# A change to a kernel

A Trainium2 kernel in Tile for eight cores. Each change is traced through the code before it is run; then its result is given, and at the end why.

## The inputs

From the reference program:

~~~python
kernel_name = 'mk_seq_postln_d1_jaxref_r2_3c4de4'
_drawn_inputs = setup_float32
def setup_float32(seed: int=0):
    np.random.seed(seed)
    _w = jnp.asarray
    def _L0_attn_setup():
        import jax, jax.numpy as jnp
        import numpy as np
        B, S, D_IN, D_H = (8, 1024, 512, 512)
        LR = 0.01
        key = jax.random.key(0)
        ks = jax.random.split(key, 6)
        return {'in_seq': jax.random.normal(ks[0], (B, S, D_IN), jnp.float32), 'theta_K': jax.random.normal(ks[1], (D_H, D_IN), jnp.float32) * 0.02, 'theta_V': jax.random.normal(ks[2], (D_H, D_IN), jnp.float32) * 0.02, 'theta_Q': jax.random.normal(ks[3], (D_H, D_IN), jnp.float32) * 0.02, 'W0': jax.random.normal(ks[4], (D_H, D_H), jnp.float32) * 0.02, 'b0': jnp.zeros((D_H,), jnp.float32)}
    _L0_attn_in = _L0_attn_setup()
    def _L0_ffn_setup():
        import jax, jax.numpy as jnp
        import numpy as np
        E = 8
        K = 2
        key = jax.random.key(0)
        ks = jax.random.split(key, 8)
        B, T, d = (4, 1024, 512)
        h = 4 * d // E
        s = 0.02
        X = jax.random.normal(ks[0], (B, T, d), jnp.float32)
        routing_W = jax.random.normal(ks[1], (E, d), jnp.float32) * s
        expert_bias = jnp.zeros((E,), jnp.float32)
        sW1 = jax.random.normal(ks[2], (d, h), jnp.float32) * s
        sb1 = jnp.zeros((h,), jnp.float32)
        sW2 = jax.random.normal(ks[3], (h, d), jnp.float32) * s
        sb2 = jnp.zeros((d,), jnp.float32)
        rW1 = jax.random.normal(ks[4], (E, d, h), jnp.float32) * s
        rb1 = jnp.zeros((E, h), jnp.float32)
        rW2 = jax.random.normal(ks[5], (E, h, d), jnp.float32) * s
        rb2 = jnp.zeros((E, d), jnp.float32)
        return dict(X=X, routing_W=routing_W, expert_bias=expert_bias, sW1=sW1, sb1=sb1, sW2=sW2, sb2=sb2, rW1=rW1, rb1=rb1, rW2=rW2, rb2=rb2)
    _L0_ffn_in = _L0_ffn_setup()
    _d = {'L0_attn_in_seq': _L0_attn_in['in_seq'], 'L0_attn_theta_K': _L0_attn_in['theta_K'], 'L0_attn_theta_V': _L0_attn_in['theta_V'], 'L0_attn_theta_Q': _L0_attn_in['theta_Q'], 'L0_attn_W0': _L0_attn_in['W0'], 'L0_attn_b0': _L0_attn_in['b0'], 'L0_ffn_routing_W': _L0_ffn_in['routing_W'], 'L0_ffn_expert_bias': _L0_ffn_in['expert_bias'], 'L0_ffn_sW1': _L0_ffn_in['sW1'], 'L0_ffn_sb1': _L0_ffn_in['sb1'], 'L0_ffn_sW2': _L0_ffn_in['sW2'], 'L0_ffn_sb2': _L0_ffn_in['sb2'], 'L0_ffn_rW1': _L0_ffn_in['rW1'], 'L0_ffn_rb1': _L0_ffn_in['rb1'], 'L0_ffn_rW2': _L0_ffn_in['rW2'], 'L0_ffn_rb2': _L0_ffn_in['rb2']}
    _x0 = _d['L0_attn_in_seq']
    _d['L0_attn_in_seq'] = jax.random.normal(jax.random.fold_in(jax.random.key(0), 1), (2, 4096, 512), dtype=_x0.dtype)
    del _x0
    return _d
def setup_float32(seed=0):
    import zlib
    import numpy as np
    out = dict(_drawn_inputs(seed))
    spreads = {'L0_attn_b0': (0.0, 0.1),
     'L0_ffn_expert_bias': (0.0, 0.1),
     'L0_ffn_sb1': (0.0, 0.506),
     'L0_ffn_sb2': (0.0, 0.1),
     'L0_ffn_rb1': (0.0, 0.324),
     'L0_ffn_rb2': (0.0, 0.1)}
    factors = {'L0_attn_theta_K': 3.154, 'L0_attn_theta_V': 3.217}
    for name, (base, spread) in spreads.items():
        noise = np.random.default_rng([zlib.crc32(name.encode()), seed]).standard_normal(out[name].shape)
        drawn = base * np.exp(spread * noise) if base else spread * noise
        out[name] = jnp.asarray(drawn.astype(out[name].dtype))
    for name, factor in factors.items():
        out[name] = (out[name] * factor).astype(out[name].dtype)
    return out
def setup_inputs():
    return {k: jnp.asarray(v).astype(jnp.bfloat16) for k, v in setup_float32(0).items()}
~~~

## The kernel

This version passes the check below. Parts that the changes do not touch are left out, as marked.

~~~python
import concourse.bass as bass
import concourse.tile as tile
from concourse import mybir
from concourse.libnrt import PhysicalAddress, get_dma_mask_from_physical, logical_to_physical_core_id
BF = mybir.dt.bfloat16
F32 = mybir.dt.float32
U32 = mybir.dt.uint32
I32 = mybir.dt.int32
ALU = mybir.AluOpType
ACT = mybir.ActivationFunctionType
P = 128
NB = 8
T = NB * P
D = 512
KC = 4
H = 256
E = 8
BETA = 0.01 * 2.0 / D
EPS = 1e-5
NA = 6
TB = T - NA * P
NT_ = (2 * NA * P + E * (P - 1)) // P
GROUPS = [list(range(8))]
SF = KC * 513 + 8
AF = 2 * KC * P + P
def input_shard_spec():
    seg = ("core_b", "hbm")
    return {
        "L0_attn_in_seq": ("core_a", seg, None),
        "L0_attn_theta_V": (seg, None),
        "L0_attn_W0": (seg, None),
        "L0_attn_b0": (seg,),
    }
NARM = 512
def _target(arm, rank):
    lg = arm.logical - arm.logical % 8 + rank
    ph = logical_to_physical_core_id(lg, arm.node_id_4, trn_type="TRN2")
    return ph, PhysicalAddress.from_phys(ph, node_id=arm.node_id_4)
def _engines(arm, ph):
    return [e for e in range(16) if get_dma_mask_from_physical(arm.pa.phys, ph) >> e & 1]
def _mask(engines):
    return sum(1 << e for e in engines)
def kernel(tc, ins, outs):
    nc = tc.nc
    out = outs[0]
    mm = nc.tensor.matmul
    x_in = ins["L0_attn_in_seq"]
    NPIECE = 8
    BP = NB // NPIECE
    res_out = [nc.dram_tensor("res_all%d" % q, [7, BP, P, D], BF) for q in range(NPIECE)]
    import contextlib
    from collections import deque
    load = {"A": 0.0, "D": 0.0}
    def evac(dst, src, scale=None, bias=None, eng=None, us=0.5):
        if eng is None:
            eng = "A" if load["A"] <= load["D"] else "D"
        load[eng] += us * (1.0 if eng == "A" else 1.3)
        if eng == "A":
            if scale is None:
                nc.scalar.copy(dst, src)
            else:
                nc.scalar.activation(dst, src, ACT.Copy, scale=scale, bias=bias or 0.0)
        else:
            if scale is None:
                nc.vector.tensor_copy(dst, src)
            elif bias is None:
                nc.vector.tensor_scalar(dst, src, scale, None, op0=ALU.mult)
            else:
                nc.vector.tensor_scalar(dst, src, scale, bias, op0=ALU.mult, op1=ALU.add)
    class Filler:
        def __init__(self):
            self.q = deque()
        def add(self, name, gen):
            self.q.append((name, gen))
        def run(self, us):
            while self.q and us > 0:
                try:
                    us -= next(self.q[0][1])
                except StopIteration:
                    self.q.popleft()
        def need(self, name):
            while any(n == name for n, _ in self.q):
                self.run(0.01)
        def settle(self):
            if self.q:
                for _ in self.q[0][1]:
                    pass
                self.q.popleft()
        def drain(self):
            while self.q:
                self.run(1.0)
    fill = Filler()
    es = contextlib.ExitStack()
    with es:
        const = es.enter_context(tc.tile_pool(name="const", bufs=1))
        ps = es.enter_context(tc.tile_pool(name="ps", bufs=5, space=bass.MemoryType.PSUM))
        fil_p = tc.tile_pool(name="psf", bufs=3, space=bass.MemoryType.PSUM)
        psf = [fil_p.__enter__()]
        man = es.enter_context(contextlib.ExitStack())
        man.enter_context(tc.manual_schedule(engines={mybir.EngineType.PE}))
        def pst(shape=(P, 512), dt=F32):
            return ps.tile(list(shape), dt, name="acc", tag="acc")
        def psfill(shape=(P, 512), dt=F32):
            if psf[0] is None:
                return pst(shape, dt)
            return psf[0].tile(list(shape), dt, name="fil", tag="fil")
        xh = const.tile([P, NB, D + 1], BF, name="xh")
        x2 = const.tile([P, NB, D], BF, name="x2")
        x2T = const.tile([P, KC, T], BF, name="x2T")
        W1 = const.tile([P, 9, KC, H], BF, name="W1")
        W2 = const.tile([P, 9, 2, D], BF, name="W2")
        b1 = const.tile([P, 18], F32, name="b1")
        b2 = const.tile([16, D], BF, name="b2")
        rWT = const.tile([P, KC, E], BF, name="rWT")
        eb = const.tile([1, E], BF, name="eb")
        ident = const.tile([P, P], BF, name="ident")
        ones = const.tile([P, P], BF, name="ones")
        sAll = const.tile([P, 4, SF], BF, name="sAll")
        rcv = const.tile([P, 4, AF], BF, name="rcv")
        cc = es.enter_context(tc.collective(
            replica_groups=GROUPS, sems=2 + NPIECE,
            shared_outs=[sAll[:], rcv[:]] + [r[:, :, :, :] for r in res_out]))
        def to_group(dst_of, src_of, sem):
            for arm in tc.SwitchCoreId([mybir.EngineType.Pool], n=NARM):
                rank = arm.logical % 8
                for c in range(4):
                    ph, pa = _target(arm, rank - rank % 4 + c)
                    cc.remote_dma(dst_of(rank % 4), src_of(c), remote_sem=sem, pid=pa.pnc, routing_id=pa.rid,
                                  dma_engine_mask=_mask(_engines(arm, ph)))
        wk = es.enter_context(tc.tile_pool(name="wk", bufs=2))
        at = tc.tile_pool(name="attn", bufs=1)
        ap_ = at.__enter__()
        thK = ap_.tile([P, KC, D], BF, name="thK")
        thQ = ap_.tile([P, KC, D], BF, name="thQ")
        thV = ap_.tile([P, D], BF, name="thV")
        W0 = ap_.tile([P, D], BF, name="W0")
        b0 = ap_.tile([1, P], BF, name="b0")
        x2d = nc.dram_tensor("x2d", [NA * P, D], BF)
        triU = const.tile([P, P], BF, name="triU")
        iotaR = const.tile([P, P], F32, name="iotaR")
        iotaP = const.tile([P, 1], F32, name="iotaP")
        iota8 = const.tile([P, E], F32, name="iota8")
        iotaT = const.tile([P, NT_], F32, name="iotaT")
        i128k = const.tile([P, E, 8], F32, name="i128k")
        ltri8 = const.tile([P, E, E], F32, name="ltri8")
        blkc = const.tile([P, 2 * NA], F32, name="blkc")
        epsc = const.tile([P, 1], F32, name="epsc")
        rb1 = const.tile([P, 2 * P], BF, name="rb1")
        nhalf = const.tile([P, 1], F32, name="nhalf")
        nc.gpsimd.memset(nhalf[:], -0.5)
        xv = x_in[0].rearrange("(n p) d -> p n d", p=P)
        def ld_x(eng, i):
            eng.dma_start(out=xh[:, i, 0:D], in_=xv[:, i, :])
        ld_x(nc.sync, 0)
        nc.scalar.dma_start(out=thK[:], in_=ins["L0_attn_theta_K"][:, :].rearrange("(c p) d -> p c d", p=P))
        for i in range(1, NB):
            ld_x(nc.sync, i)
        nc.scalar.dma_start(out=W0[:], in_=ins["L0_attn_W0"][:, :])
        nc.scalar.dma_start(out=thV[:], in_=ins["L0_attn_theta_V"][:, :])
        nc.scalar.dma_start(out=b0[:], in_=ins["L0_attn_b0"][None, :])
        nc.sync.dma_start(out=thQ[:], in_=ins["L0_attn_theta_Q"][:, :].rearrange("(c p) d -> p c d", p=P))
        nc.sync.dma_start(out=W1[:, 0:8], in_=ins["L0_ffn_rW1"][:, :, :].rearrange("e (c p) h -> p e c h", p=P))
        nc.sync.dma_start(out=W1[:, 8], in_=ins["L0_ffn_sW1"][:, :].rearrange("(c p) h -> p c h", p=P))
        nc.sync.dma_start(out=W2[:, 0:8], in_=ins["L0_ffn_rW2"][:, :, :].rearrange("e (c p) d -> p e c d", p=P))
        nc.sync.dma_start(out=W2[:, 8], in_=ins["L0_ffn_sW2"][:, :].rearrange("(c p) d -> p c d", p=P))
        nc.sync.dma_start(out=b2[0:8, :], in_=ins["L0_ffn_rb2"][:, :])
        nc.sync.dma_start(out=b2[8:9, :], in_=ins["L0_ffn_sb2"][None, :])
        nc.sync.dma_start(out=eb[:], in_=ins["L0_ffn_expert_bias"][None, :])
        nc.gpsimd.memset(ones[:], 1.0)
        nc.gpsimd.memset(xh[:, :, D:D + 1], 1.0)
        nc.gpsimd.affine_select(out=ident[:], in_=ones[:], pattern=[[-1, P]], compare_op=ALU.is_equal,
                                fill=0.0, base=0, channel_multiplier=1)
        maskS = ap_.tile([P, 4, P], F32, name="maskS")
        maskP = ap_.tile([P, P], F32, name="maskP")
        nc.gpsimd.memset(maskS[:], -BETA)
        nc.gpsimd.memset(maskP[:], BETA)
        nc.gpsimd.affine_select(out=maskS[:], in_=maskS[:], pattern=[[0, 4], [1, P]], compare_op=ALU.is_gt,
                                fill=0.0, base=0, channel_multiplier=-1)
        nc.gpsimd.affine_select(out=maskP[:], in_=maskP[:], pattern=[[1, P]], compare_op=ALU.is_ge,
                                fill=0.0, base=0, channel_multiplier=-1)
        def transpose_to(dst, srcs):
            t = pst((P, len(srcs), P), BF)
            for k, s in enumerate(srcs):
                nc.tensor.transpose(t[:, k, :], s, ident[:])
            evac(dst, t[:], us=0.35)
        def transpose_fill(dst, srcs):
            t = psfill((P, len(srcs), P), BF)
            for k, s in enumerate(srcs):
                nc.tensor.transpose(t[:, k, :], s, ident[:])
                if k < len(srcs) - 1:
                    yield 0.07
            evac(dst, t[:], us=0.35)
            yield 0.07
        xT = ap_.tile([P, KC, T], BF, name="xT", tag="xT")
        thKT = ap_.tile([P, KC, D], BF, name="thKT", tag="thT")
# ... lines 196 to 200 left out
        KT = ap_.tile([P, KC, T], BF, name="KT", tag="KT")
        Kh = ap_.tile([P, NB, D + 1], BF, name="Kh", tag="Kh")
# ... lines 203 to 210 left out
        ident4 = ap_.tile([P, 4, P], BF, name="ident4")
        nident = ap_.tile([P, P], BF, name="nident")
# ... lines 213 to 215 left out
        AT = ap_.tile([P, 20 * P], BF, name="AT")
        PT = ap_.tile([P, 20 * P], BF, name="PT")
        QT = ap_.tile([P, KC, T], BF, name="QT")
        thQT = ap_.tile([P, KC, D], BF, name="thQT", tag="thT")
        Zx = ap_.tile([P, NB, D + 1], BF, name="Zx")
        wcol = ap_.tile([P, NB], F32, name="wcol")
        w0T = ap_.tile([P, KC, P], BF, name="w0T")
        R1 = ap_.tile([P, KC, D + 1], BF, name="R1")
        scb = ap_.tile([P, D + 1], BF, name="scb")
        s1h = ap_.tile([P, KC], F32, name="s1h")
        nbeta = ap_.tile([P, P], BF, name="nbeta")
        nc.gpsimd.memset(nbeta[:], BETA)
        identB = ap_.tile([P, P], BF, name="identB")
        nc.gpsimd.tensor_scalar(identB[:], ident[:], 1.0 / BETA, None, op0=ALU.mult)
        def tri(t, j, t0, w):
            h, b = j // 4, j % 4
            o = (10 * h + 4 * b - b * (b - 1) // 2) * P + t0 - j * P
            return t[:, o:o + w]
        inv_p = tc.tile_pool(name="inv", bufs=2)
        inv = inv_p.__enter__()
        def f_off(dst, lT, rT, scale, j, t0, w):
            a = psfill((P, w))
            for k in range(KC):
                mm(a[:], lhsT=lT[:, k, j * P:(j + 1) * P], rhs=rT[:, k, t0:t0 + w], start=(k == 0), stop=(k == KC - 1))
                if k < KC - 1:
                    yield 0.25 * w / 512
            evac(tri(dst, j, t0, w), a[:], scale, scale, us=0.45 * w / 512 + 0.05)
            yield 0.25 * w / 512
        def offs(name, dst, lT, rT, scale):
            for j in range(NB):
                t0, t1 = (j + 1) * P, 512 * (j // 4 + 1)
                if t0 < t1:
                    fill.add("%s%d" % (name, j), f_off(dst, lT, rT, scale, j, t0, t1 - t0))
        def f_qt(n, m):
            a = psfill()
            for k in range(KC):
                mm(a[:], lhsT=thQT[:, k, m * P:(m + 1) * P], rhs=xT[:, k, n * 512:(n + 1) * 512],
                   start=(k == 0), stop=(k == KC - 1))
                if k < KC - 1:
                    yield 0.25
            evac(QT[:, m, n * 512:(n + 1) * 512], a[:])
            yield 0.25
        def f_qdiag(j):
            t0 = j * P
            a = psfill((P, P))
            for k in range(KC):
                mm(a[:], lhsT=KT[:, k, t0:t0 + P], rhs=QT[:, k, t0:t0 + P], start=(k == 0), stop=(k == KC - 1))
                if k < KC - 1:
                    yield 0.07
            nc.vector.scalar_tensor_tensor(out=tri(PT, j, t0, P), in0=a[:], scalar=1.0, in1=maskP[:],
                                           op0=ALU.add, op1=ALU.mult)
            load["D"] += 0.25
            yield 0.07
        def f_pz(n, m):
            a = psfill()
            for s in range(4 * n, 4 * n + 4):
                o = s * P - n * 512
                mm(a[:, o:512], lhsT=Zx[:, s, m * P:(m + 1) * P], rhs=tri(PT, s, s * P, 512 - o),
                   start=(s == 4 * n), stop=(n == 0 and s == 3))
                if n == 1 or s < 3:
                    yield 0.25 * (512 - o) / 512
            if n == 1:
# ... lines 278 to 282 left out
                load["D"] += 0.65
            else:
                evac(PZT[:, m, 0:512], a[:])
            yield 0.1
# ... lines 287 to 300 left out
        nc.gpsimd.memset(rb1[:], 0.0)
        nc.sync.dma_start(out=rb1[0:8, :], in_=ins["L0_ffn_rb1"][:, :])
        def iota(t, pattern, base=0, cm=0):
            nc.gpsimd.iota(t, pattern=pattern, base=base, channel_multiplier=cm, allow_small_or_imprecise_dtypes=True)
        nc.gpsimd.affine_select(out=triU[:], in_=ones[:], pattern=[[1, P]], compare_op=ALU.is_gt, fill=0.0, base=0,
                                channel_multiplier=-1)
        iota(iotaR[:], [[1, P]])
        iota(iotaP[:], [[0, 1]], cm=1)
        iota(iota8[:], [[1, E]])
        iota(iotaT[:], [[1, NT_]])
        iota(i128k[:], [[0, E], [128, 8]])
        iota(blkc[:], [[0, 2], [1, NA]])
        nc.gpsimd.memset(ltri8[:], 1.0)
        nc.gpsimd.affine_select(out=ltri8[:], in_=ltri8[:], pattern=[[1, E], [-1, E]], compare_op=ALU.is_gt, fill=0.0, base=0,
                                channel_multiplier=0)
        nc.gpsimd.memset(epsc[:], EPS)
        b1r = inv.tile([18, P], BF, name="b1r", bufs=1)
        nc.sync.dma_start(out=b1r[0:16, :], in_=ins["L0_ffn_rb1"][:, :].rearrange("e (c p) -> (e c) p", p=P))
        nc.sync.dma_start(out=b1r[16:18, :], in_=ins["L0_ffn_sb1"][:].rearrange("(c p) -> c p", p=P))
        rWr = inv.tile([E, D], BF, name="rWr", bufs=1)
        nc.sync.dma_start(out=rWr[:], in_=ins["L0_ffn_routing_W"][:, :])
        def f_small():
            t = psfill((P, 18), BF)
            nc.tensor.transpose(t[:], b1r[:], ident[0:18, 0:18])
            nc.vector.tensor_copy(b1[:], t[:])
            yield 0.05
            t = psfill((P, KC, E), BF)
            for k in range(KC):
                nc.tensor.transpose(t[:, k, :], rWr[:, k * P:(k + 1) * P], ident[0:E, 0:E])
            nc.vector.tensor_copy(rWT[:], t[:])
            yield 0.1
# ... lines 332 to 345 left out
        NT = inv.tile([P, NB, P], BF, name="NT", tag="NT")
        Nn = inv.tile([P, NB, P], BF, name="Nn", tag="Nn")
        TT = inv.tile([P, NB, P], BF, name="TT", tag="TT")
# ... lines 349 to 362 left out
        for lev in range(6):
            NT2 = inv.tile([P, NB, P], BF, name="NT2", tag="NT")
            Nn2 = inv.tile([P, NB, P], BF, name="Nn2", tag="Nn")
            TT2 = inv.tile([P, NB, P], BF, name="TT2", tag="TT")
# ... lines 367 to 389 left out
        def z_pre(i):
            for h, (c0, c1) in enumerate(halves):
                a = accs[i, h] = pst((P, c1 - c0))
                if i >= 4:
                    for k in range(KC):
                        mm(a[:], lhsT=KT[:, k, i * P:(i + 1) * P], rhs=R1[:, k, c0:c1], start=(k == 0), stop=(i == 4 and k == KC - 1))
                        yield 0.13
                for j in range(4 * (i // 4), i - 1):
                    mm(a[:], lhsT=tri(AT, j, i * P, P), rhs=Zx[:, j, c0:c1], start=(j == 0), stop=False)
                    yield 0.13
# ... lines 400 to 417 left out
        xs = ap_.tile([P, 4, D + 1], F32, name="xs", tag="xs")
        for i in range(NB):
# ... lines 420 to 426 left out
            if i % 4:
                fill.need("kk%d" % (i - 1))
            pre = z_pre(i + 1) if i + 1 < NB and i + 1 != 4 else iter(())
            rs = []
            for h, (c0, c1) in enumerate(halves):
                if i == 0:
                    rs.append(xh[:, 0, c0:c1])
                    continue
                if i == 1:
# ... lines 436 to 439 left out
                r = inv.tile([P, 257], BF, name="r", tag="r", bufs=4)
                nc.vector.tensor_tensor(r[:, 0:c1 - c0], xh[:, i, c0:c1] if i < 4 else xs[:, i - 4, c0:c1], a[:], op=ALU.subtract)
                rs.append(r[:, 0:c1 - c0])
            def gap(us):
                for _ in range(8):
                    if us <= 0:
                        return
                    c = next(pre, None)
                    if c is None:
                        break
                    us -= c
                fill.run(us)
# ... lines 452 to 463 left out
        sS = ap_.tile([P, SF], BF, name="sS")
        nc.gpsimd.memset(sS[:, KC * 513:], 0.0)
        for c in range(KC):
            for (c0, c1) in halves:
# ... lines 468 to 470 left out
                for k in range(c0 // P, c0 // P + 2):
                    mm(a[:, k * P - c0:(k + 1) * P - c0], lhsT=R1[:, k, c * P:(c + 1) * P], rhs=identB[:], start=False,
                       stop=(c0 == 0 and k == 1))
                if c0:
                    for i in range(4):
                        mm(a[:, 256:257], lhsT=Zx[:, i, c * P:(c + 1) * P], rhs=ones[:, 0:1], start=False, stop=(i == 3))
                evac(sS[:, c * 513 + c0:c * 513 + c1], a[:], BETA, us=0.3)
            if c == 1:
                to_group(lambda r: sAll[:, r, 0:2 * 513], lambda c: sS[:, 0:2 * 513], cc.sems[0])
        a = pst((P, 8))
        for c in range(KC):
# ... lines 482 to 485 left out
        nc.vector.tensor_scalar(sS[:, KC * 513:KC * 513 + 5], a[:, 0:5], BETA, None, op0=ALU.mult)
        to_group(lambda r: sAll[:, r, 2 * 513:SF], lambda c: sS[:, 2 * 513:SF], cc.sems[0])
        cc.wait_inc(cc.sems[0], 128, acquire=[sAll[:]], expected_ns=5000)
        PZT = ap_.tile([P, KC, T], BF, name="PZT", tag="xs")
        for n in range(2):
# ... lines 491 to 498 left out
        st_p = tc.tile_pool(name="pstate", bufs=1, space=bass.MemoryType.PSUM)
        pss = st_p.__enter__()
        Ep = pss.tile([P, KC, P], F32, name="Ep")
        Wp = pss.tile([P, KC, P], F32, name="Wp")
        bp = pss.tile([P, P], F32, name="bp")
        nw0T = inv.tile([P, KC, P], BF, name="nw0T", bufs=1)
# ... lines 505 to 512 left out
        mm(bp[:], lhsT=ones[0:1, :], rhs=b0[:], start=True, stop=True)
        sMy = sAll
        snd = ap_.tile([P, 4, AF], BF, name="snd", tag="Kh")
        s1f = inv.tile([P, 3, 8], F32, name="s1f", bufs=1)
        Dg = inv.tile([P, 3, 5, P], BF, name="Dg", bufs=1)
        for j in range(4):
# ... lines 519 to 527 left out
            if j < 3:
# ... lines 529 to 532 left out
                Bn = inv.tile([P, KC, P], BF, name="Bn", tag="Bn")
                for h in range(2):
# ... lines 535 to 541 left out
                    if h == 0:
                        nc.scalar.activation(Bn[:, 0:2, :], a[:], ACT.Copy, scale=-1.0)
                    else:
                        nc.vector.tensor_scalar(Bn[:, 2:4, :], a[:], -1.0, None, op0=ALU.mult)
                for k in range(KC):
# ... lines 547 to 554 left out
                mm(Wp[:], lhsT=nident[:], rhs=Bn[:], start=False, stop=True, skip_group_check=True)
        to_group(lambda r: rcv[:, r, :], lambda c: snd[:, c, :], cc.sems[1])
        cc.wait_inc(cc.sems[1], 64, acquire=[rcv[:]], expected_ns=4500)
        st = rcv
        st_p.__exit__(None, None, None)
        fill.drain()
        xbs = [ap_.tile([P, 4, D], F32, name="xb%d" % h, tag=("xT", "KT")[h]) for h in range(2)]
        def resid(i):
            xb = xbs[i // 4][:, i % 4, :]
            xbv = xb.rearrange("p (c q) -> p c q", c=KC)
            if i in (0, 2):
                nc.vector.scalar_tensor_tensor(out=xbv, in0=st[:, :, 1024:1152], scalar=wcol[:, i:i + 1],
                                               in1=xh[:, i, 0:D].rearrange("p (c q) -> p c q", c=KC),
                                               op0=ALU.mult, op1=ALU.add)
            else:
                nc.scalar.activation(xbv, st[:, :, 1024:1152], ACT.Copy, scale=wcol[:, i:i + 1])
                nc.gpsimd.tensor_tensor(xb, xb, xh[:, i, 0:D], op=ALU.add)
        pman = tc.manual_schedule(engines={mybir.EngineType.Pool})
        pman.__enter__()
        for i in range(3):
            resid(i)
        def layernorm(dst, y):
            stt = wk.tile([P, 6], F32, name="stt", tag="stt", bufs=4)
            mv = wk.tile([P, 4], F32, name="mv", tag="mv", bufs=4)
            nc.vector.bn_stats(stt[:], y)
            nc.vector.bn_aggr(mv[:, 0:2], stt[:])
            nc.vector.tensor_scalar(mv[:, 1:2], mv[:, 1:2], EPS, None, op0=ALU.add)
            nc.vector.tensor_scalar(mv[:, 0:1], mv[:, 0:1], -1.0, None, op0=ALU.mult)
            nc.gpsimd.tensor_tensor(mv[:, 2:3], mv[:, 1:2], nhalf[:, 0:1], op=ALU.pow)
            nc.gpsimd.tensor_tensor(mv[:, 3:4], mv[:, 0:1], mv[:, 2:3], op=ALU.mult)
            nc.scalar.activation(dst, y, ACT.Identity, bias=mv[:, 3:4], scale=mv[:, 2:3])
        L = wk.tile([P, NB, E], F32, name="L", bufs=1)
        def attn_out(i):
# ... lines 588 to 593 left out
            y = wk.tile([P, D], F32, name="y", tag="y", bufs=3)
            nc.vector.tensor_tensor(y[:], a[:], xbs[i // 4][:, i % 4, :], op=ALU.add)
            layernorm(x2[:, i, :], y[:])
            if i < NA:
                nc.sync.dma_start(out=x2d[i * P:(i + 1) * P, :], in_=x2[:, i, :])
            if i + 3 < NB:
                resid(i + 3)
        def attn_T(i):
            transpose_to(x2T[:, :, i * P:(i + 1) * P], [x2[:, i, k * P:(k + 1) * P] for k in range(KC)])
# ... lines 603 to 609 left out
        psf[0] = es.enter_context(tc.tile_pool(name="psm", bufs=3, space=bass.MemoryType.PSUM))
        fp = es.enter_context(tc.tile_pool(name="ffn", bufs=1))
        gate = fp.tile([P, NB, E], F32, name="gate")
        mask12 = fp.tile([P, 2, NB, E], BF, name="mask12")
        M = fp.tile([P, NB, E], BF, name="M")
        I8 = fp.tile([P, NB, 8], U32, name="I8")
        F8 = fp.tile([P, NB, 8], F32, name="F8")
        m8 = fp.tile([P, NB, 8], F32, name="m8")
        cmb = fp.tile([P, NB, 16], BF, name="cmb")
        cT = fp.tile([16, T], BF, name="cT")
        cbc = fp.tile([P, E, TB], BF, name="cbc")
        res = fp.tile([P, NB, D], BF, name="res")
        nc.gpsimd.memset(cmb[:], 0.0)
        nc.gpsimd.memset(cmb[:, :, 8:9], 1.0)
        hsS = fp.tile([P, 2, T], BF, name="hsS")
        hsB = fp.tile([P, 16, TB], BF, name="hsB")
        turn = [0]
        def fpst(shape=(P, 512), dt=F32):
            turn[0] = (turn[0] + 1) % 8
            return pst(shape, dt) if turn[0] in (0, 2, 4, 5, 7) else psfill(shape, dt)
        def shared1(n, m):
            a = fpst()
            for k in range(KC):
                mm(a[:], lhsT=W1[:, 8, k, m * P:(m + 1) * P], rhs=x2T[:, k, n * 512:(n + 1) * 512],
                   start=(k == 0), stop=(k == KC - 1))
            nc.scalar.activation(hsS[:, m, n * 512:(n + 1) * 512], a[:], ACT.Silu, bias=b1[:, 16 + m:17 + m])
# ... lines 636 to 644 left out
            for i in range(i0, i1):
                nc.vector.max(m8[:, i, :], L[:, i, :])
            for i in range(i0, i1):
                nc.vector.max_index(I8[:, i, :], m8[:, i, :], L[:, i, :])
            nc.vector.tensor_copy(F8[:, i0:i1, 0:2], I8[:, i0:i1, 0:2])
            for k in range(2):
                nc.vector.tensor_tensor(mask12[:, k, i0:i1, :], iota8[:].unsqueeze(1).to_broadcast([P, nb, E]),
                                        F8[:, i0:i1, k:k + 1].to_broadcast([P, nb, E]), op=ALU.is_equal)
            nc.vector.tensor_tensor(M[:, i0:i1, :], mask12[:, 0, i0:i1, :], mask12[:, 1, i0:i1, :], op=ALU.add)
        slots = fp.tile([P, 2 * NA], U32, name="slots")
        idx = fp.tile([P, NT_], U32, name="idx")
        te_i = fp.tile([1, 32], I32, name="te_i")
        e1h = fp.tile([P, 32], BF, name="e1h")
        rnk = {}
        def rank_mm():
            a = fpst((P, NA + 1, E))
            rnk["a"] = a
            mm(a[:, 0:NA, :], lhsT=triU[:], rhs=M[:, 0:NA, :], start=True, stop=False, skip_group_check=True)
            for b in range(NA):
                mm(a[:, b + 1:NA + 1, :], lhsT=ones[:], rhs=M[:, b:b + 1, :].to_broadcast([P, NA - b, E]),
                   start=False, stop=(b == NA - 1), skip_group_check=True)
            rk = fp.tile([P, NA + 1, E], F32, name="rk")
            nc.vector.tensor_copy(rk[:], a[:])
            c64 = fp.tile([P, E, 8], F32, name="c64")
            nc.vector.tensor_tensor(c64[:], rk[:, NA, :].unsqueeze(2).to_broadcast([P, E, 8]), i128k[:], op=ALU.is_gt)
            nt = fp.tile([P, E], F32, name="nt")
            nc.vector.tensor_reduce(nt[:], c64[:], axis=mybir.AxisListType.X, op=ALU.add)
            c65 = fp.tile([P, E, E], F32, name="c65")
            nc.vector.tensor_tensor(c65[:], ltri8[:], nt[:].unsqueeze(1).to_broadcast([P, E, E]), op=ALU.mult)
            tb = fp.tile([P, E], F32, name="tb")
            nc.vector.tensor_reduce(tb[:], c65[:], axis=mybir.AxisListType.X, op=ALU.add)
            tb128 = fp.tile([P, E], F32, name="tb128")
            nc.vector.tensor_scalar(tb128[:], tb[:], 128.0, None, op0=ALU.mult)
            nc.vector.tensor_tensor(rk[:, 0:NA, :], rk[:, 0:NA, :], tb128[:].unsqueeze(1).to_broadcast([P, NA, E]), op=ALU.add)
            pk = fp.tile([P, 2 * NA], F32, name="pk")
            for k in range(2):
                pr = fp.tile([P, NA, E], F32, name="pr%d" % k)
                nc.vector.tensor_tensor(pr[:], mask12[:, k, 0:NA, :], rk[:, 0:NA, :], op=ALU.mult)
                nc.vector.tensor_reduce(pk[:, k * NA:(k + 1) * NA], pr[:], axis=mybir.AxisListType.X, op=ALU.add)
            nc.vector.tensor_copy(slots[:], pk[:])
            rI = fp.tile([P, 2, 2 * NA], U32, name="rI")
            nc.vector.tensor_scalar(rI[:, 0, :], slots[:], 127, None, op0=ALU.bitwise_and)
            nc.vector.tensor_scalar(rI[:, 1, :], slots[:], 7, None, op0=ALU.logical_shift_right)
            rF = fp.tile([P, 2, 2 * NA], F32, name="rF")
            nc.vector.tensor_copy(rF[:], rI[:])
            Boh = fp.tile([P, 2 * NA, NT_], BF, name="Boh")
            nc.vector.tensor_tensor(Boh[:], iotaT[:].unsqueeze(1).to_broadcast([P, 2 * NA, NT_]),
                                    rF[:, 1, :].unsqueeze(2).to_broadcast([P, 2 * NA, NT_]), op=ALU.is_equal)
            rhs2 = fp.tile([P, 2 * NA, 2, NT_], BF, name="rhs2")
            nc.vector.tensor_scalar(rhs2[:, :, 0, :], Boh[:], iotaP[:, 0:1], None, op0=ALU.mult)
            nc.vector.tensor_tensor(rhs2[:, :, 1, :], Boh[:], blkc[:].unsqueeze(2).to_broadcast([P, 2 * NA, NT_]), op=ALU.mult)
            Aoh = fp.tile([P, 2 * NA, P], BF, name="Aoh")
            for j in range(2 * NA):
                nc.vector.tensor_scalar(Aoh[:, j, :], iotaR[:], rF[:, 0, j:j + 1], None, op0=ALU.is_equal)
            c66 = fp.tile([P, NT_, E], F32, name="c66")
            nc.vector.tensor_tensor(c66[:], iotaT[:].unsqueeze(2).to_broadcast([P, NT_, E]),
                                    tb[:].unsqueeze(1).to_broadcast([P, NT_, E]), op=ALU.is_ge)
            te = fp.tile([P, NT_], F32, name="te")
            nc.vector.tensor_reduce(te[:], c66[:], axis=mybir.AxisListType.X, op=ALU.add)
            nc.vector.tensor_scalar(te[:], te[:], -1.0, None, op0=ALU.add)
            nc.vector.tensor_copy(te_i[0:1, 0:NT_], te[0:1, :])
            nc.vector.tensor_scalar(e1h[:, 0:NT_], te[:], iotaP[:, 0:1], None, op0=ALU.is_equal)
            rnk["Aoh"], rnk["rhs2"] = Aoh, rhs2
        def idx_mm():
            a = fpst((P, 2, NT_))
            for j in range(2 * NA):
                mm(a[:], lhsT=rnk["Aoh"][:, j, :], rhs=rnk["rhs2"][:, j], start=(j == 0), stop=(j == 2 * NA - 1))
            lo = fp.tile([P, NT_], F32, name="lo")
            nc.vector.tensor_copy(lo[:], a[:, 0, :])
            nc.vector.scalar_tensor_tensor(out=idx[:], in0=a[:, 1, :], scalar=128.0, in1=lo[:], op0=ALU.mult, op1=ALU.add)
        def dense1(e):
            a = fpst((P, 2, TB))
            for m in range(2):
                for k in range(KC):
                    mm(a[:, m, :], lhsT=W1[:, e, k, m * P:(m + 1) * P], rhs=x2T[:, k, NA * P:T],
                       start=(k == 0), stop=(k == KC - 1))
            for m in range(2):
                q = 2 * e + m
                nc.scalar.activation(hsB[:, q, :], a[:, m, :], ACT.Silu, bias=b1[:, q:q + 1])
        def combine_T():
            for h in range(2):
                t = fpst((16, 4, P), BF)
                for q in range(4):
                    nc.tensor.transpose(t[:, q, :], cmb[:, 4 * h + q, :], ident[:])
                nc.vector.tensor_copy(cT[:, h * 512:(h + 1) * 512], t[:].rearrange("p a b -> p (a b)"))
            cdr = nc.dram_tensor("cdr", [E, TB], BF)
            nc.sync.dma_start(out=cdr[:, :], in_=cT[0:E, NA * P:T])
            nc.sync.dma_start(out=cbc[:], in_=cdr[:, :].partition_broadcast(P))
            for e in range(E):
                nc.vector.tensor_tensor(hsB[:, 2 * e:2 * e + 2, :], hsB[:, 2 * e:2 * e + 2, :],
                                        cbc[:, e:e + 1, :].to_broadcast([P, 2, TB]), op=ALU.mult)
        yd = nc.dram_tensor("yd", [NT_ * P, D], BF)
        def tile_gather(t):
            xg = fp.tile([P, D], BF, name="xg", tag="xg", bufs=4)
            nc.gpsimd.indirect_dma_start(out=xg[:], out_offset=None, in_=x2d[:, :],
                                         in_offset=bass.IndirectOffsetOnAxis(ap=idx[:, t:t + 1], axis=0))
            return xg
        def tile_T(t, xg, done):
            tp = fpst((P, KC, P), BF)
            for k in range(KC):
                nc.tensor.transpose(tp[:, k, :], xg[:, k * P:(k + 1) * P], ident[:])
                yield
            xgT = fp.tile([P, KC, P], BF, name="xgT", tag="xgT", bufs=3)
            nc.vector.tensor_copy(xgT[:], tp[:])
            done[t] = xgT
        def tile_1(t, v, xgT, done):
            a = fpst((P, 2, P))
            for m in range(2):
                for k in range(KC):
                    mm(a[:, m, :], lhsT=W1[:, bass.ds(v, 1), k, m * P:(m + 1) * P], rhs=xgT[:, k, :],
                       start=(k == 0), stop=False)
                    yield
                mm(a[:, m, :], lhsT=rb1[:, m * P:(m + 1) * P], rhs=e1h[:, t:t + 1].to_broadcast([P, P]), start=False, stop=True)
                yield
            hg = fp.tile([P, 2, P], BF, name="hg", tag="hg", bufs=3)
            nc.scalar.activation(hg[:], a[:], ACT.Silu)
            done[t] = hg
        def tile_2(t, v, hg):
            a = fpst()
            for m in range(2):
                mm(a[:], lhsT=hg[:, m, :], rhs=W2[:, bass.ds(v, 1), m, :], start=(m == 0), stop=(m == 1))
                yield
            yb = fp.tile([P, D], BF, name="yb", tag="yb", bufs=3)
            evac(yb[:], a[:])
            nc.sync.dma_start(out=yd[t * P:(t + 1) * P, :], in_=yb[:])
        ov = out[:, :, :].rearrange("b s d -> (b s) d").rearrange("(r n p) d -> r n p d", r=8, p=P)
        def send(q, i):
            sem = cc.sems[2 + q]
            src = res[:, i:i + 1, :]
            nc.scalar.dma_start(out=ov[0, i:i + 1].rearrange("n p d -> p n d"), in_=src)
            for arm in tc.SwitchCoreId([mybir.EngineType.Pool, mybir.EngineType.SP], n=NARM):
                rank = arm.logical % 8
                if rank == 0:
                    cc.wait_inc(sem, 3 * 16 + 4 * 8, acquire=[res_out[q][:, :, :, :]])
                    nc.sync.dma_start(out=ov[1:8, i:i + 1], in_=res_out[q][:, :, :, :])
                else:
                    ph, pa = _target(arm, 0)
                    cc.remote_dma(res_out[q][rank - 1].rearrange("n p d -> p n d"), src, remote_sem=sem,
                                  pid=pa.pnc, routing_id=pa.rid, dma_engine_mask=_mask(_engines(arm, ph)))
        def layernorm2(dst, y):
            stt = wk.tile([P, 6], F32, name="stt", tag="stt", bufs=4)
            mv = wk.tile([P, 4], F32, name="mv", tag="mv", bufs=4)
            nc.vector.bn_stats(stt[:], y)
            nc.vector.bn_aggr(mv[:, 0:2], stt[:])
            nc.scalar.activation(mv[:, 2:3], mv[:, 1:2], ACT.Sqrt, bias=epsc[:, 0:1])
            nc.vector.reciprocal(mv[:, 2:3], mv[:, 2:3])
            nc.vector.scalar_tensor_tensor(out=mv[:, 3:4], in0=mv[:, 0:1], scalar=-1.0, in1=mv[:, 2:3],
                                           op0=ALU.mult, op1=ALU.mult)
            nc.scalar.activation(dst, y, ACT.Identity, bias=mv[:, 3:4], scale=mv[:, 2:3])
        def out_base(i):
            a = fpst()
            tb = slice(i * P, (i + 1) * P)
            for m in range(2):
                mm(a[:], lhsT=hsS[:, m, tb], rhs=W2[:, 8, m, :], start=(m == 0), stop=False)
            mm(a[:], lhsT=cT[0:9, tb], rhs=b2[0:9, :], start=False, stop=False)
            mm(a[:], lhsT=ident[:], rhs=x2[:, i, :], start=False, stop=False)
            return a
        def out_dense(i, a):
            o = (i - NA) * P
            for q in range(16):
                mm(a[:], lhsT=hsB[:, q, o:o + P], rhs=W2[:, q // 2, q % 2, :], start=False, stop=(q == 15))
                yield
        def out_sorted(i, a, ys):
            for k in range(2):
                mm(a[:], lhsT=dg[:, k * NA + i, :], rhs=ys[k][:], start=False, stop=(k == 1))
        def gather_y(i):
            ys = []
            for k in range(2):
                yg = fp.tile([P, D], BF, name="yg", tag="yg", bufs=2 * NA)
                j = k * NA + i
                nc.gpsimd.indirect_dma_start(out=yg[:], out_offset=None, in_=yd[:, :],
                                             in_offset=bass.IndirectOffsetOnAxis(ap=slots[:, j:j + 1], axis=0))
                ys.append(yg)
            return ys
        gk = fp.tile([P, 2, NA], F32, name="gk")
        dg = fp.tile([P, 2 * NA, P], BF, name="dg")
        shared1(0, 0)
        routing(0, NA)
        shared1(0, 1)
        for i in range(NA, NB):
            attn_T(i)
        routing(NA, NB)
        with tc.manual_schedule(engines={mybir.EngineType.Activation}):
            shared1(1, 0)
            rank_mm()
            shared1(1, 1)
            nc.scalar.activation(gate[:], L[:], ACT.Softplus)
            nc.scalar.activation(gate[:], gate[:], ACT.Sqrt)
            nc.vector.tensor_tensor(cmb[:, :, 0:8], gate[:], M[:], op=ALU.mult)
            for e in range(4):
                dense1(e)
            idx_mm()
        xgs = {t: tile_gather(t) for t in range(4)}
        dense1(4)
        combine_T_done = False
        _, vals = nc.values_load_multi_w_load_instructions(
            te_i[0:1, 0:NT_], engines=[mybir.EngineType.PE], min_val=0, max_val=E - 1,
            skip_runtime_bounds_check_because="an expert of a tile counts the experts that start at or before it, less one")
        for e in range(5, E):
            dense1(e)
        xT_, h_ = {}, {}
        for s in range(NT_ + 2):
            gens = []
            if 2 <= s:
                gens.append((tile_2(s - 2, vals[s - 2], h_.pop(s - 2)), (2, 9)))
            if s < NT_:
                gens.append((tile_T(s, xgs.pop(s), xT_), (0, 4, 6, 11)))
                if s + 4 < NT_:
                    xgs[s + 4] = tile_gather(s + 4)
            t1 = tile_1(s - 1, vals[s - 1], xT_.pop(s - 1), h_) if 1 <= s <= NT_ else iter(())
            for step in range(13):
                next(t1, None)
                for g, at_ in gens:
                    if step in at_:
                        next(g, None)
            for g in [t1] + [g for g, _ in gens]:
                for _ in g:
                    pass
            if s == 3:
                combine_T()
                for k in range(2):
                    pg = fp.tile([P, NA, E], F32, name="pg%d" % k)
                    nc.vector.tensor_tensor(pg[:], gate[:, 0:NA, :], mask12[:, k, 0:NA, :], op=ALU.mult)
                    nc.vector.tensor_reduce(gk[:, k, :], pg[:], axis=mybir.AxisListType.X, op=ALU.add)
                for k in range(2):
                    for i in range(NA):
                        nc.vector.tensor_scalar(dg[:, k * NA + i, :], ident[:], gk[:, k, i:i + 1], None, op0=ALU.mult)
        ygs = {i: gather_y(i) for i in range(NA)}
        base = {i: out_base(i) for i in range(NA)}
        dense = []
        for i in range(NA, NB):
            base[i] = out_base(i)
            dense.append(out_dense(i, base[i]))
        def finish(q, i):
            layernorm2(res[:, i, :], base[i][:])
            send(q, i)
        for i in range(NA):
            out_sorted(i, base[i], ygs[i])
            finish(i, i)
            for _ in range(6):
                while dense and next(dense[0], 0) == 0:
                    dense.pop(0)
        for i in range(NA, NB):
            finish(i, i)
        man.close()
~~~

## The check

Each version is built for the chip and then run in the instruction-level simulator with its race detector on. The run must end, and the outputs must be finite and agree with the reference within bounds. A version can fail by a data race, a semaphore race, a deadlock, NaN or inf, wrong values, a read of memory that it has not written, or a refusal by the build. The simulator fills memory that was never written with NaN and refuses most reads of bytes that still belong to an earlier tile. Tile gives a tile its slot at its first write; tiles of one tag take their slots in the order in which the code first writes them, while other ready work may be reordered; a deadlock over slots is found when the kernel is built. The race detector takes semaphore waits and drains, with what follows from them, as order. Queue order serves between TensorE's matmuls and transposes, except in the row-tile case below; on another engine it does not order a compute instruction's write after an earlier compute instruction's read, whatever the distance. It also counts as data races, when nothing orders them, two engines on one PSUM bank and 32-partition quadrant, reads included; two matmuls from different row tiles of one tiling mode into one bank and quadrant; and two Pool instructions in which different Q7 cores both read or both write the same 16 partitions, the cores being counted from each operand's start partition. A wait on an engine's compute instruction covers its earlier compute instructions. Most reads of SBUF or PSUM bytes last written under another tensor's name are refused, padding included.

## Change 1, to the kernel above

~~~diff
--- before.py
+++ after.py
@@ -744,7 +744,7 @@
             for k in range(KC):
                 nc.tensor.transpose(tp[:, k, :], xg[:, k * P:(k + 1) * P], ident[:])
                 yield
-            xgT = fp.tile([P, KC, P], BF, name="xgT", tag="xgT", bufs=3)
+            xgT = fp.tile([P, KC, P], BF, name="xgT", tag="xgT", bufs=4)
             nc.vector.tensor_copy(xgT[:], tp[:])
             done[t] = xgT
         def tile_1(t, v, xgT, done):
@@ -756,7 +756,7 @@
                     yield
                 mm(a[:, m, :], lhsT=rb1[:, m * P:(m + 1) * P], rhs=e1h[:, t:t + 1].to_broadcast([P, P]), start=False, stop=True)
                 yield
-            hg = fp.tile([P, 2, P], BF, name="hg", tag="hg", bufs=3)
+            hg = fp.tile([P, 2, P], BF, name="hg", tag="hg", bufs=4)
             nc.scalar.activation(hg[:], a[:], ACT.Silu)
             done[t] = hg
         def tile_2(t, v, hg):
@@ -768,6 +768,11 @@
             evac(yb[:], a[:])
             nc.sync.dma_start(out=yd[t * P:(t + 1) * P, :], in_=yb[:])
         ov = out[:, :, :].rearrange("b s d -> (b s) d").rearrange("(r n p) d -> r n p d", r=8, p=P)
+        land = {}
+        sv = sAll[:].rearrange("p a b -> p (a b)")
+        for q in range(2):
+            land[q] = sv[:, q * 3584:(q + 1) * 3584].rearrange("p (r d) -> p r d", r=7)
+        land[2] = rcv[:].rearrange("p a b -> p (a b)")[:, 0:3584].rearrange("p (r d) -> p r d", r=7)
         def send(q, i):
             sem = cc.sems[2 + q]
             src = res[:, i:i + 1, :]
@@ -775,11 +780,16 @@
             for arm in tc.SwitchCoreId([mybir.EngineType.Pool, mybir.EngineType.SP], n=NARM):
                 rank = arm.logical % 8
                 if rank == 0:
+                    if q in land:
+                        cc.wait_inc(sem, 3 * 16 + 4 * 8, acquire=[land[q]])
+                        nc.sync.dma_start(out=ov[1:8, i].rearrange("r p d -> p r d"), in_=land[q])
+                        continue
                     cc.wait_inc(sem, 3 * 16 + 4 * 8, acquire=[res_out[q][:, :, :, :]])
                     nc.sync.dma_start(out=ov[1:8, i:i + 1], in_=res_out[q][:, :, :, :])
                 else:
                     ph, pa = _target(arm, 0)
-                    cc.remote_dma(res_out[q][rank - 1].rearrange("n p d -> p n d"), src, remote_sem=sem,
+                    dst = land[q][:, rank - 1:rank, :] if q in land else res_out[q][rank - 1].rearrange("n p d -> p n d")
+                    cc.remote_dma(dst, src, remote_sem=sem,
                                   pid=pa.pnc, routing_id=pa.rid, dma_engine_mask=_mask(_engines(arm, ph)))
         def layernorm2(dst, y):
             stt = wk.tile([P, 6], F32, name="stt", tag="stt", bufs=4)
@@ -843,15 +853,15 @@
         for e in range(5, E):
             dense1(e)
         xT_, h_ = {}, {}
-        for s in range(NT_ + 2):
+        for s in range(NT_ + 4):
             gens = []
-            if 2 <= s:
-                gens.append((tile_2(s - 2, vals[s - 2], h_.pop(s - 2)), (2, 9)))
+            if s >= 4:
+                gens.append((tile_2(s - 4, vals[s - 4], h_.pop(s - 4)), (2, 9)))
             if s < NT_:
                 gens.append((tile_T(s, xgs.pop(s), xT_), (0, 4, 6, 11)))
                 if s + 4 < NT_:
                     xgs[s + 4] = tile_gather(s + 4)
-            t1 = tile_1(s - 1, vals[s - 1], xT_.pop(s - 1), h_) if 1 <= s <= NT_ else iter(())
+            t1 = tile_1(s - 2, vals[s - 2], xT_.pop(s - 2), h_) if 2 <= s < NT_ + 2 else iter(())
             for step in range(13):
                 next(t1, None)
                 for g, at_ in gens:
@@ -869,21 +879,24 @@
                 for k in range(2):
                     for i in range(NA):
                         nc.vector.tensor_scalar(dg[:, k * NA + i, :], ident[:], gk[:, k, i:i + 1], None, op0=ALU.mult)
-        ygs = {i: gather_y(i) for i in range(NA)}
-        base = {i: out_base(i) for i in range(NA)}
-        dense = []
-        for i in range(NA, NB):
-            base[i] = out_base(i)
-            dense.append(out_dense(i, base[i]))
-        def finish(q, i):
-            layernorm2(res[:, i, :], base[i][:])
-            send(q, i)
-        for i in range(NA):
-            out_sorted(i, base[i], ygs[i])
-            finish(i, i)
-            for _ in range(6):
-                while dense and next(dense[0], 0) == 0:
-                    dense.pop(0)
-        for i in range(NA, NB):
-            finish(i, i)
+        with tc.manual_schedule(engines={mybir.EngineType.Pool}):
+            ygs = {i: gather_y(i) for i in range(4)}
+            base = {i: out_base(i) for i in range(NA)}
+            dense = []
+            for i in range(NA, NB):
+                base[i] = out_base(i)
+                dense.append(out_dense(i, base[i]))
+            def finish(q, i):
+                layernorm2(res[:, i, :], base[i][:])
+                send(q, i)
+            for i in range(NA):
+                out_sorted(i, base[i], ygs[i])
+                finish(i, i)
+                if i + 4 < NA:
+                    ygs[i + 4] = gather_y(i + 4)
+                for _ in range(6):
+                    while dense and next(dense[0], 0) == 0:
+                        dense.pop(0)
+            for i in range(NA, NB):
+                finish(i, i)
         man.close()
~~~

### Trace

1. Hunks in order.
   - `xgT` goes from 3 to 4 slots (+1024 B per partition).
   - `hg` goes from 3 to 4 slots (+512 B).
   - `land[0]` and `land[1]` are views of `sAll`, and `land[2]` is a view of `rcv`.
   - `send` for q = 0, 1, 2 has rank 0 acquire `land[q]` and store it to `ov`; ranks 1 to 7 write into rank 0's `land[q]` instead of `res_out[q]`.
   - The expert loop runs to `NT_ + 4`, with `tile_1` two trips behind and `tile_2` four.
   - The tail goes under a Pool manual schedule, with four `gather_y` calls ahead and the other two after `finish`.

2. Slot growth is 1536 B per partition. The total cannot be formed from the printed parts, and the growth is small, so no sum is attempted.

3. Do the loop indices pair up? `NT_` = (1536 + 1016) // 128 = 19, so s runs 0..22.
   - s = 0 and 1: only `tile_T(0)` and `tile_T(1)`.
   - s = 2: `tile_1` pops `xT_[0]`, filled at s = 0, and fills `h_[0]`.
   - s = 4: `tile_2` pops `h_[0]`.
   - s = 10: `tile_T(10)`, `tile_1(8)`, `tile_2(6)`.
   - s = 20: `tile_1(18)`, allowed by `s < NT_ + 2`.
   - s = 22: `tile_2(18)`.

   Every tile passes each stage once, and `vals` is indexed 0..18.

4. Can the slots hold the longer lag? At trip s, `xgT` s is written while s-2 is read and s-1 waits, which makes three of four. For `hg`, s-2 is written, s-3 waits and s-4 is read, again three of four. `xg` keeps four slots: `tile_gather(s+4)` takes the slot of tile s, whose only readers are the transposes of trip s, and these do not depend on that gather. No slot cycle arises.

5. Can PSUM run short? `fpst` takes five of every eight turns from `acc` and three from `fil`, whatever the phase. The eight `base` tiles are eight consecutive turns, so they fit five and three exactly. Earlier accumulators are released by their evacuations, which do not wait on `base`. Each generator of the expert loop calls `fpst` just before its first matmul or transpose, so first writes follow code order.

6. Can the Pool order of the tail deadlock? On rank 0 it is gathers 0..3, `wait_inc` for q = 0, gather 4, `wait_inc` for q = 1, gather 5, and then the rest. The wait for q = 0 needs only the peers' block 0. A peer's Pool runs its gathers and remote writes without waiting for a result of rank 0 in this tail. `out_sorted(4)` waits for gather 4 and stands on the PE queue after block 0. `yg` has twelve slots for twelve tiles. The order is acyclic.

7. Shapes and bounds of the new buffers. SF = 4 * 513 + 8 = 2060, so `sAll` holds 8240 elements per partition; the views take 0..3583 and 3584..7167. AF = 1152, so `rcv` holds 4608, and 3584 fit. `land[q]` is [128, 7, 512]. A peer's destination `land[q][:, rank - 1:rank, :]` is [128, 1, 512], as is `res[:, i:i + 1, :]`. The store target `ov[1:8, i]` rearranged is [128, 7, 512]. Partitions stay in dim 0, and both ends are SBUF or DRAM, legal for a DMA. The unused last elements of each buffer are not read by the new code. The `continue` only goes on to the next arm.

8. Semaphore values. `send` q still uses `cc.sems[2 + q]` with 3 * 16 + 4 * 8 = 80; the target and the engine mask are unchanged, so the increments still meet the wait. No semaphore is shared with `cc.sems[0]` or `cc.sems[1]`. No semaphore race follows.

9. The remaining question is whether rank 0 has finished with `sAll` and `rcv` when a peer writes there. Earlier uses on rank 0:
   - `to_group` writes land in `sAll[:, r, ...]`.
   - `cc.wait_inc(cc.sems[0], 128, acquire=[sAll[:]], ...)` is followed by `sMy = sAll` and the work that builds `snd`.
   - `rcv` is written by the last `to_group`; then `st = rcv` is read by `resid(i)` through `st[:, :, 1024:1152]` for i = 0..7. Other reads stand in lines left out, at which no guess is made.

10. What could order these before the remote write? Rank 0's own `acquire=[land[q]]` makes rank 0 order its later store after the arrival. It is executed on rank 0 and sends nothing to the peers, so it cannot hold back their writes. A peer's write waits for its own `res` block from `layernorm2`, and the printed arm `cc.remote_dma(dst, src, remote_sem=sem, ...)` contains no wait on a signal that rank 0 raises after its last read.

11. Is there an indirect path through the two exchanges? `to_group` addresses `rank - rank % 4 + c`, so the exchanges stay within 0..3 and 4..7. Ranks 4 to 7 receive nothing from rank 0 there, yet write into its `sAll` and `rcv` at q = 0, 1, 2. Any start-up readiness of the shared buffers would precede rank 0's reads and could not cover them. A slow rank 0 may still be reading `sAll`, or its group may still be filling it, when rank 4 sends block 0.

12. Ranks 1 to 3 do wait for rank 0's `snd`, sent after the `sAll` reads that build it. That covers those reads of `sAll`, but not `rcv`: rank 0 reads `rcv` in `resid` only after that exchange. Rank 1's q = 2 write covers columns 0..511 of flattened `rcv`; rank 3 covers 1024..1535, which includes `st[:, 0, 1024:1152]` read by `resid`. No later message goes from rank 0 to rank 3. That pair is unordered on printed lines alone.

13. Did the earlier form have this hazard? `res_out[q]` was separate DRAM for each q, written once by each peer and read only after the 80 count, so no earlier reader existed. Reusing the exchange buffers creates the write-after-read pair across cores. The Trainium skill's overview states that engines synchronize only through semaphores; elapsed time is no such order.

14. Weighing: the loop, slots, PSUM, shapes and counts close. The unordered remote writes into rank 0's `sAll` and `rcv` do not close. In ordinary timing the blocks arrive long after the reads, so values would probably be right, and the fault would show as a data race. The remaining doubt is whether the detector compares a peer's write with rank 0's earlier reads. The forecast is a data race.

Verdict before the run: it fails with a data race (chance of passing: 30 in 100).

### Result

The version failed with a data race.

~~~text
concourse.bass_interp.WorkerRaceCondition: Worker process crashed during simulation: 1 (exit code 1)
Worker 1 raised bass_rust.RaceCondition: Multi-core race on sAll_116: prior op issued by core 0, current op issued by core 1 (detected on core 0)
WRITE(sAll_116) without proper synchronization with prior op READ(sAll_116) which is core 0 PE instruction #1487, but this WRITE is only synchronized with core 0 PE instructions through #1474.
Prior Instruction I-14968 :  PE Ldweights in=[dt.bfloat16@sAll_116_set+3599:[[8240, 128], [1, 128]]] tile_size=(128, 128) tile_position=(0, 0)  layer=timed_kernel
Current Instruction I-9559 :  PL RemoteDMAHostgenTriggerAnt wait:S[monotonic_255]>=R[Pool_monotonic_255_cnt] out=[dt.bfloat16@sAll_116_set+3584:[[8240, 128], [1, 512]]] in=[dt.bfloat16@res_7932_set+512:[[4096, 128], [1, 512]]] local_sem_update=SyncUpdate(sync_type='semaphore', id=125, ant_name='DMAHOSTGEN2_88', update_mode='sem-add-imm', update_value=16, update_reg=None) dma_engine_masks=[65535] alu_ops=[0] n_srcs=[1] n_dsts=[1] dst_core_ids=[4] dst_routing_ids=[0] dst_write_sems=[104] dst_write_sem_names=['collective_3_88'] src_core_ids=[256] src_read_sems=[256] src_read_sem_names=['']  layer [cut]
Prior Instruction Traceback:
File "kernel.py", line 539, in kernel
mm(a[:, q, :], lhsT=sMy[:, j, k * 513 + c * P:k * 513 + (c + 1) * P], rhs=Eb[:, k, :],
Current Instruction Traceback:
File "kernel.py", line 894, in kernel
finish(i, i)
File "kernel.py", line 891, in finish
send(q, i)
File "kernel.py", line 792, in send
cc.remote_dma(dst, src, remote_sem=sem,
~~~

## Trying a fix

The message sets core 1's `cc.remote_dma` at elements 3584 to 4095 of core 0's `sAll`, which is `land[1]` for rank 1, against core 0's PE read at 3599 = 2060 + 3 * 513, so j = 1, k = 3, c = 0. The write follows PE only through #1474, the read is #1487. Step 12 took the `snd` exchange as cover, but rank 1 receives only `snd[:, 1, :]`, likely complete before that j = 1 matmul; ranks 4 to 7 receive nothing. The `land` views set the fault off, in `rcv` too. Rank 0 must tell all seven peers that its reads are over. Overwriting the landing ranges first collects every local reader, printed or not. The message needs its own count, a source outside the ranges, and a destination nobody has read: the peers' `res_out[0]`. Each peer must block its sends on it.

~~~diff
--- before.py
+++ after.py
@@ -119,5 +119,5 @@
         rcv = const.tile([P, 4, AF], BF, name="rcv")
         cc = es.enter_context(tc.collective(
-            replica_groups=GROUPS, sems=2 + NPIECE,
+            replica_groups=GROUPS, sems=3 + NPIECE,
             shared_outs=[sAll[:], rcv[:]] + [r[:, :, :, :] for r in res_out]))
         def to_group(dst_of, src_of, sem):
@@ -789,4 +789,7 @@
                 else:
                     ph, pa = _target(arm, 0)
+                    if q == 0:
+                        cc.wait_inc(cc.sems[2 + NPIECE], bin(get_dma_mask_from_physical(ph, arm.pa.phys) & 65535).count("1"),
+                                    acquire=[res_out[0][:, :, :, :]], block_collective=True)
                     dst = land[q][:, rank - 1:rank, :] if q in land else res_out[q][rank - 1].rearrange("n p d -> p n d")
                     cc.remote_dma(dst, src, remote_sem=sem,
@@ -845,4 +848,16 @@
                 dense1(e)
             idx_mm()
+        rv = rcv[:].rearrange("p a b -> p (a b)")
+        nc.gpsimd.memset(rv[:, 0:3584], 0.0)
+        nc.gpsimd.memset(sv[:, 0:7168], 0.0)
+        nc.vector.tensor_tensor(sv[:, 7168:7680], rv[:, 0:512], sv[:, 0:512], op=ALU.add)
+        for arm in tc.SwitchCoreId([mybir.EngineType.Pool], n=NARM):
+            if arm.logical % 8 == 0:
+                for c in range(1, 8):
+                    ph, pa = _target(arm, c)
+                    cc.remote_dma(res_out[0][0].rearrange("n p d -> p n d"),
+                                  sv[:, 7168:7680].rearrange("p (n d) -> p n d", n=1),
+                                  remote_sem=cc.sems[2 + NPIECE], pid=pa.pnc, routing_id=pa.rid,
+                                  dma_engine_mask=_mask(_engines(arm, ph)))
         xgs = {t: tile_gather(t) for t in range(4)}
         dense1(4)
~~~

The two memsets wait for every earlier local use of the landing bytes, the add reads both results, and the seven messages read the add's output. Each peer's Pool wait then stands before all its sends, so `sAll` and `rcv` are both covered without a cycle. New risks are the eleventh collective semaphore, the engine counts from rank 0 to its peers, unequal totals over the arms, and whether an arm accepts the blocking wait. The ordering argument is firm; the interface less so. Chance of passing: 66 in 100.

The patched version passed the check.

The run passed, which confirms the patch as a whole; it was not run on a chip. It cures the fault for the check with a real signal and keeps all three `land` views. It gives up the peers' freedom to send block 0 before rank 0's message, and all eight cores clear their buffers. "before all its sends" is too wide: both `to_group` exchanges come earlier. That `snd[:, 1, :]` was complete first is a guess at left-out lines.

## Why change 1 failed

The rule that decides the case comes from the message: a remote write must be ordered after the owner's earlier reads of those bytes, and what supplies this is a signal that the owner raises after them and that the sender waits for, directly or through another core. Core 0's `acquire=[land[q]]` orders only its own later accesses. Before the change `res_out[q]` protected these lines, having no earlier reader. The failing version was not run on a chip; core 1's write comes after its whole expert phase, so the read would probably be over by then, though no signal makes it so.

On a chip. In ordinary timing no harm to the result on a chip is likely, but no signal rules it out (not run).

The trace in hindsight. The forecast was right. Steps 9 to 11 decided it. Step 12 is false in "That covers those reads of `sAll`": the reported pair is such a read, and the step rested on left-out lines that write `snd`. Step 6 is false in treating `wait_inc` as a place in Pool order ("`wait_inc` for q = 0, gather 4"): without `block_collective=True` it executes nothing and holds no engine. Step 10's "It is executed on rank 0" is false likewise. The result settles step 14's doubt: the detector does compare a peer's write with core 0's earlier reads. The `rcv` pairs and those of ranks 4 to 7 were not reported; the patched version puts rank 0's message before those writes too.

To carry over. When a buffer from an earlier exchange is reused as the landing area of a remote write, check for each sender that its write waits, directly or through another core, for a signal that the owner raises after its last read of those bytes; receiving one slice of the owner's data need not cover reads the owner makes after filling that slice.
